# Software pipelining of the x input path: earlier load, hi/lo split and bias add of the next graphs, with the transposed activations moved to another buffer

A Trainium2 kernel in raw Bass, reviewed for correctness before it was run.

## The reference

~~~python
import numpy as np
import jax
import jax.numpy as jnp
def _softmax(x, axis=-1):
    return jax.nn.softmax(x, axis=axis)
def _gelu(x):
    return jax.nn.gelu(x, approximate=True)
def _silu(x):
    return jax.nn.silu(x)
def _sigmoid(x):
    return jax.nn.sigmoid(x)
def _layernorm(x, axis=-1, eps=1e-05):
    m = jnp.mean(x, axis=axis, keepdims=True)
    v = jnp.var(x, axis=axis, keepdims=True)
    return (x - m) / jnp.sqrt(v + eps)
def _scatter_add(tgt, idx, src, axis=0):
    return tgt.at[idx].add(src)
def _segment_sum(src, seg, n):
    return jax.ops.segment_sum(src, seg, n)
kernel_name = 'mk_adj_resnorm_d2_adj_r2_a84031'
def setup_inputs(seed: int=0):
    np.random.seed(seed)
    _w = jnp.asarray
    def _rec_inputs():
        import jax
        import jax.numpy as jnp
        _gk = jax.random.key(seed)
        x = -0.0003929 + 0.9999 * jax.random.normal(jax.random.fold_in(_gk, 1), (16, 512, 256), jnp.float32)
        _a = jax.random.bernoulli(jax.random.fold_in(_gk, 2), 0.015625, (16, 512, 512))
        _a = jnp.logical_or(_a, jnp.swapaxes(_a, -1, -2))
        _a = jnp.logical_or(_a, jnp.eye(512, dtype=bool))
        _af = _a.astype(jnp.float32)
        _af = _af * jax.random.uniform(jax.random.fold_in(_gk, 3), (16, 512, 512), jnp.float32, 0.05, 1)
        adj = _af
        return (x, adj)
    x, adj = _rec_inputs()
    def _L0_gnn_setup():
        import jax, jax.numpy as jnp
        import numpy as np
        B, N, F_IN, F_HID, F_OUT = (32, 512, 256, 256, 256)
        def _gcn_layer(x, adj, W, b):
            support = jnp.einsum('bnf,fh->bnh', x, W)
            return jnp.einsum('bnm,bmh->bnh', adj, support) + b
        key = jax.random.key(seed)
        ks = jax.random.split(key, 8)
        def xavier(k, fan_in, fan_out):
            bound = float(np.sqrt(6.0 / (fan_in + fan_out)))
            return jax.random.uniform(k, (fan_in, fan_out), jnp.float32, -bound, bound)
        return {'batch_graph': jax.random.normal(ks[0], (B, N, F_IN), jnp.float32), 'adj': jax.random.uniform(ks[1], (B, N, N), jnp.float32), 'W1': xavier(ks[2], F_IN, F_HID), 'b1': jnp.zeros((F_HID,), jnp.float32), 'W2': xavier(ks[3], F_HID, F_HID), 'b2': jnp.zeros((F_HID,), jnp.float32), 'W3': xavier(ks[4], F_HID, F_OUT), 'b3': jnp.zeros((F_OUT,), jnp.float32)}
    _L0_gnn_all = _L0_gnn_setup()
    _L0_gnn_in = {k: v for k, v in _L0_gnn_all.items() if k in ('W1', 'b1', 'W2', 'b2', 'W3', 'b3')}
    del _L0_gnn_all
    def _L1_gnn_setup():
        import jax, jax.numpy as jnp
        import numpy as np
        EMBED_DIM = 256
        NUM_HEADS = 8
        HEAD_DIM = EMBED_DIM // NUM_HEADS
        SCALE = HEAD_DIM ** (-0.5)
        B, S = (16, 512)
        key = jax.random.key(seed)
        ks = jax.random.split(key, 12)
        init = lambda k, shape: jax.random.normal(k, shape, dtype=jnp.float32) * EMBED_DIM ** (-0.5)
        return {'x': jax.random.normal(ks[0], (B, S, EMBED_DIM), dtype=jnp.float32), 'adj_matrix': jax.random.uniform(ks[1], (B, S, S), dtype=jnp.float32), 'bond_matrix': jax.random.uniform(ks[2], (B, S, S), dtype=jnp.float32), 'Wq': init(ks[3], (EMBED_DIM, EMBED_DIM)), 'bq': jnp.zeros((EMBED_DIM,), jnp.float32), 'Wk': init(ks[4], (EMBED_DIM, EMBED_DIM)), 'bk': jnp.zeros((EMBED_DIM,), jnp.float32), 'Wv': init(ks[5], (EMBED_DIM, EMBED_DIM)), 'bv': jnp.zeros((EMBED_DIM,), jnp.float32), 'Wo': init(ks[6], (EMBED_DIM, EMBED_DIM)), 'bo': jnp.zeros((EMBED_DIM,), jnp.float32), 'seq_len': S}
    _L1_gnn_all = _L1_gnn_setup()
    _L1_gnn_in = {k: v for k, v in _L1_gnn_all.items() if k in ('Wq', 'bq', 'Wk', 'bk', 'Wv', 'bv', 'Wo', 'bo')}
    del _L1_gnn_all
    return {'x': x, 'adj': adj, 'L0_gnn_W1': _L0_gnn_in['W1'], 'L0_gnn_b1': _L0_gnn_in['b1'], 'L0_gnn_W2': _L0_gnn_in['W2'], 'L0_gnn_b2': _L0_gnn_in['b2'], 'L0_gnn_W3': _L0_gnn_in['W3'], 'L0_gnn_b3': _L0_gnn_in['b3'], 'L1_gnn_Wq': _L1_gnn_in['Wq'], 'L1_gnn_bq': _L1_gnn_in['bq'], 'L1_gnn_Wk': _L1_gnn_in['Wk'], 'L1_gnn_bk': _L1_gnn_in['bk'], 'L1_gnn_Wv': _L1_gnn_in['Wv'], 'L1_gnn_bv': _L1_gnn_in['bv'], 'L1_gnn_Wo': _L1_gnn_in['Wo'], 'L1_gnn_bo': _L1_gnn_in['bo']}
def reference(x, adj, L0_gnn_W1, L0_gnn_b1, L0_gnn_W2, L0_gnn_b2, L0_gnn_W3, L0_gnn_b3, L1_gnn_Wq, L1_gnn_bq, L1_gnn_Wk, L1_gnn_bk, L1_gnn_Wv, L1_gnn_bv, L1_gnn_Wo, L1_gnn_bo):
    import jax
    import jax.numpy as jnp
    def _L0_gnn_ref(batch_graph, adj, W1, b1, W2, b2, W3, b3):
        import jax, jax.numpy as jnp
        import numpy as np
        B, N, F_IN, F_HID, F_OUT = (32, 512, 256, 256, 256)
        def _gcn_layer(x, adj, W, b):
            support = jnp.einsum('bnf,fh->bnh', x, W)
            return jnp.einsum('bnm,bmh->bnh', adj, support) + b
        x = jax.nn.relu(_gcn_layer(batch_graph, adj, W1, b1))
        x = jax.nn.relu(_gcn_layer(x, adj, W2, b2))
        out = _gcn_layer(x, adj, W3, b3)
        return out
    def _L1_gnn_ref(x, adj_matrix, bond_matrix, Wq, bq, Wk, bk, Wv, bv, Wo, bo, seq_len):
        import jax, jax.numpy as jnp
        import numpy as np
        EMBED_DIM = 256
        NUM_HEADS = 8
        HEAD_DIM = EMBED_DIM // NUM_HEADS
        SCALE = HEAD_DIM ** (-0.5)
        B, S = (16, 512)
        b = x.shape[0]
        def proj(W, bias):
            y = jnp.einsum('bse,fe->bsf', x, W) + bias
            return y.reshape(b, seq_len, NUM_HEADS, HEAD_DIM).transpose(0, 2, 1, 3)
        q, k, v = (proj(Wq, bq), proj(Wk, bk), proj(Wv, bv))
        scores = jnp.einsum('bhqd,bhkd->bhqk', q, k) * SCALE
        mask = (adj_matrix + bond_matrix)[:, None, :, :]
        scores = scores * mask
        attn = jax.nn.softmax(scores, axis=-1)
        ctx = jnp.einsum('bhqk,bhkd->bhqd', attn, v)
        ctx = ctx.transpose(0, 2, 1, 3).reshape(b, seq_len, EMBED_DIM)
        return jnp.einsum('bse,fe->bsf', ctx, Wo) + bo
    x = _layernorm(x + _L0_gnn_ref(x, adj, L0_gnn_W1, L0_gnn_b1, L0_gnn_W2, L0_gnn_b2, L0_gnn_W3, L0_gnn_b3), axis=-1)
    x = _layernorm(x + _L1_gnn_ref(x, adj, adj, L1_gnn_Wq, L1_gnn_bq, L1_gnn_Wk, L1_gnn_bk, L1_gnn_Wv, L1_gnn_bv, L1_gnn_Wo, L1_gnn_bo, 512), axis=-1)
    return x
_drawn_inputs = setup_inputs
def setup_inputs(seed=0):
    import zlib
    import numpy as np
    out = dict(_drawn_inputs(seed))
    spreads = {'L0_gnn_b1': (0.0, 0.1),
     'L0_gnn_b2': (0.0, 0.8),
     'L0_gnn_b3': (0.0, 2.0),
     'L1_gnn_bq': (0.0, 2.0),
     'L1_gnn_bk': (0.0, 2.0),
     'L1_gnn_bv': (0.0, 0.1),
     'L1_gnn_bo': (0.0, 0.1)}
    factors = {'L1_gnn_Wq': 8.0, 'L1_gnn_Wk': 8.0}
    for name, (base, spread) in spreads.items():
        noise = np.random.default_rng([zlib.crc32(name.encode()), seed]).standard_normal(out[name].shape)
        drawn = base * np.exp(spread * noise) if base else spread * noise
        out[name] = jnp.asarray(drawn.astype(out[name].dtype))
    for name, factor in factors.items():
        out[name] = (out[name] * factor).astype(out[name].dtype)
    return out
~~~

## The kernel before

This version passed the check below.

Parts that the change does not touch are left out, as marked.

~~~python
from contextlib import ExitStack
import numpy as np
import concourse.bass as bass
from concourse import mybir
F32 = mybir.dt.float32
F32R = mybir.dt.float32r
ALU = mybir.AluOpType
ACT = mybir.ActivationFunctionType
P = 128
HEADS = 8
EPS = 1e-5
ADJ_T, AX, H1, S2, H2, S3, OUT3, X_T, K0, Q0, V, K1, Q1 = 0, 4, 6, 8, 10, 12, 14, 18, 20, 21, 22, 24, 25
JOBS = 26
JOB_BANKS = 3
BANK = [j % JOB_BANKS for j in range(JOBS)]
PARTS = [2 if j in (AX, AX + 1, H2, H2 + 1) else 1 for j in range(JOBS)]
PLAN = {
    0: [(0, 0), (1, 0)], 1: [(2, 0), (3, 0)],
    2: [(AX, 0)], 3: [(AX, 1)], 4: [(AX + 1, 0)], 6: [(AX + 1, 1)],
    7: [(H1, 0)], 8: [(H1 + 1, 0)],
    10: [(S2, 0)], 11: [(S2 + 1, 0)],
    12: [(H2, 0)], 14: [(H2, 1)], 15: [(H2 + 1, 0)], 16: [(H2 + 1, 1)],
    18: [(S3, 0)], 19: [(S3 + 1, 0)],
    20: [(OUT3, 0)], 21: [(OUT3 + 1, 0)], 22: [(OUT3 + 2, 0)], 23: [(OUT3 + 3, 0)],
    25: [(X_T, 0), (X_T + 1, 0)],
    26: [(K0, 0)], 27: [(Q0, 0)], 28: [(V, 0)], 29: [(V + 1, 0)], 30: [(K1, 0)], 31: [(Q1, 0)],
}
assert [x for i in sorted(PLAN) for x in PLAN[i]] == [(j, k) for j in range(JOBS) for k in range(PARTS[j])]
RELU_JOBS = (H1, H1 + 1, H2, H2 + 1)
VECTOR_ONLY = (*range(OUT3, X_T), V, V + 1)
SCALAR_JOBS = [j for j in range(JOBS) if j not in VECTOR_ONLY]
EXP_LAG, TRANSPOSE_LAG = 1, 4
RINV_LAG, PV_LAG, CTX_LAG, WO_LAG, Y2_LAG, STATS2_LAG, NORM2_LAG = 6, 9, 9, 10, 11, 11, 12
NORM1_LAG = 1
DRAIN_SLOTS = NORM2_LAG - 3
def gcn_attention_kernel(nc, x, adj, W1, b1, W2, b2, W3, b3, Wq, bq, Wk, bk, Wv, bv, Wo, bo, out):
    B, N, F = x.shape
    NT, FC = N // P, F // P
    DH = F // HEADS
    GROUP = P // DH
    GROUPS = HEADS // GROUP
    SLOTS = HEADS * NT
    STEPS = SLOTS // GROUP
    TERMS = P // DH
    assert (NT, FC, DH, GROUP, GROUPS, TERMS) == (4, 2, 32, 4, 2, 4)
    SCORE_SCALE = 2.0 * DH ** -0.5
    STACK_DMAS = 2 * TERMS
    ACT_COPIES = 3
    x_v = x.rearrange("b (t p) f -> b p t f", p=P)
    adj_v = adj.rearrange("b (t p) m -> b p t m", p=P)
    out_v = out.rearrange("b (t p) f -> b p t f", p=P)
    with ExitStack() as ctx:
        def sb(name, shape, dt=F32):
            return ctx.enter_context(nc.sbuf_tensor(name, shape, dt))
        def sem(name):
            return ctx.enter_context(nc.semaphore(name))
        ident = sb("ident", [P, P])
        adj_in = sb("adj_in", [P, NT, N])
        mask = sb("mask", [P, NT, N])
        adjT = [sb(f"adjT_{k}", [P, NT, N], F32R) for k in "hl"]
        x_in = sb("x_in", [P, NT, F])
        xs = [sb(f"xs_{k}", [P, NT * F], F32R) for k in "hl"]
        xb = sb("xb", [P, NT, F])
        prod = [sb(f"prod_{k}", [P, NT * F], F32R) for k in "hl"]
        hid = sb("hid", [P, FC, N])
        hids = [sb(f"hids_{k}", [P, FC, N], F32R) for k in "hl"]
        y1 = sb("y1", [P, 2, 2, F])
        xn = sb("xn", [P, NT, F])
        res = sb("res", [P, NT, F])
        qk = {t: [sb(f"{t}_{k}", [P, GROUPS, N], F32R) for k in "hl"] for t in "qk"}
        stack = {t: sb(f"{t}_stack", [P, HEADS, N], F32R) for t in "qk"}
        v_new = sb("v_new", [P, NT, F])
# ... lines 73 to 79 left out
        out_sb = sb("out_sb", [P, 2, F])
        w_gcn = [sb(f"w_gcn_{k}", [P, 3, FC, F], F32R) for k in "hl"]
        w_qkv = [sb(f"w_qkv_{k}", [P, 3, FC, F], F32R) for k in "hl"]
        w_o = sb("w_o", [P, FC, F])
        b_cols = sb("b_cols", [P, 4, FC])
# ... lines 85 to 103 left out
        def ps(name):
            return ctx.enter_context(nc.psum_tensor(name, [P, N], F32))
# ... lines 106 to 135 left out
        def due(graph, per_graph, count):
            b, off = graph
            n = b * per_graph + (off * per_graph + count)
            return None if isinstance(n, int) and n <= 0 else n
        def held(eng, value):
            return eng.to_reg(value) if value is not None and not isinstance(value, int) else value
        def ago(b, slot, lag):
            return ((b, 0), slot - lag) if slot >= lag else ((b, -1), slot - lag + SLOTS)
        def iterations(eng, iteration, last_looped):
            iteration(-1)
            iteration(0)
            with eng.Fori(1, last_looped + 1) as b:
                iteration(b)
            for b in range(last_looped + 1, B):
                iteration(b)
            iteration(B)
        def slots(b):
            return range(DRAIN_SLOTS if isinstance(b, int) and b == B else SLOTS)
        def jobs_in(slot):
            return [j for j, part in PLAN.get(slot, []) if part == PARTS[j] - 1]
        def last_in_bank(j):
            return max(k if k < j else k - JOBS for k in range(JOBS) if k != j and BANK[k] == BANK[j])
        def scalar_count(j):
            return sum(k <= j for k in SCALAR_JOBS)
        def act_copies(slot):
            return ACT_COPIES * (slot // GROUP) + min(slot % GROUP, ACT_COPIES)
        def split_target(j):
            if j < AX:
                return [t[:, j, :] for t in adjT]
            if j < H1:
                return [t[:, (j - AX) * N:(j - AX + 1) * N] for t in prod]
            if S2 <= j < H2:
                return [t[:, (j - S2) * N:(j - S2 + 1) * N] for t in prod]
            if S3 <= j < OUT3:
                return [t[:, (j - S3) * N:(j - S3 + 1) * N] for t in prod]
            if X_T <= j < K0:
                return [t[:, (j - X_T) * N:(j - X_T + 1) * N] for t in xs]
            raise ValueError(j)
        block = ctx.enter_context(nc.Block())
        @block.sync
        def _(sp):
            for n, w in enumerate((W1, W2, W3, Wq, Wk, Wv, Wo)):
                sp.dma_start(staged[:, n, :, :], w.rearrange("(c p) f -> p c f", p=P)).then_inc(w_loaded, 16)
            sp.dma_start(x_in[:], x_v[0]).then_inc(x_loaded, 16)
            sp.dma_start(adj_in[:], adj_v[0]).then_inc(adj_loaded, 16)
            for n, v in enumerate((b1, b2, bq, bk)):
                sp.dma_start(b_staged[FC * (n % 2):FC * (n % 2 + 1), n // 2, :], v.rearrange("(c p) -> c p", p=P)).then_inc(w_loaded, 16)
            for n, v in enumerate((b3, bv, bo)):
                sp.dma_start(b_rows[:, n, :], v.partition_broadcast(P)).then_inc(w_loaded, 16)
            def load_inputs(b):
                graph = (b, 2)
                if not exists(graph):
                    return
                n = held(sp, due((b, 1), JOBS, ADJ_T + NT))
                sp.wait_ge(ident_ready, 1)
                sp.wait_ge(job_made, n)
                sp.dma_start(adj_in[:], adj_v[b + 2]).then_inc(adj_loaded, 16)
                n = held(sp, due((b, 1), NT, NT))
                sp.wait_ge(ident_ready, 1)
                sp.wait_ge(xb_ready, n)
                sp.dma_start(x_in[:], x_v[b + 2]).then_inc(x_loaded, 16)
            def load_mask(b, t):
                if exists((b, 1)):
                    if (n := held(sp, due((b, 0), SLOTS, SLOTS - (NT - 1 - t) * GROUP))) is not None:
                        sp.wait_ge(ident_ready, 1)
                        sp.wait_ge(masked_ready, n)
                    sp.dma_start(mask[:, t, :], adj_v[b + 1, :, t, :]).then_inc(mask_loaded[t], 16)
            def stack_group(b, g, t):
                if exists((b, 1)):
                    n = held(sp, due((b, 1), JOBS, {"k": (K0, K1), "q": (Q0, Q1)}[t][g] + 1))
                    sp.wait_ge(ident_ready, 1)
                    sp.wait_ge(job_done, n)
                    if (n := held(sp, due((b, 0), SLOTS, SLOTS // GROUPS * (g + 1)))) is not None:
                        sp.wait_ge(ident_ready, 1)
                        sp.wait_ge(scores_made, n)
                    for term in range(TERMS):
# ... lines 212 to 215 left out
            def copy_v(b, g):
                if exists((b, 1)):
                    n = held(sp, due((b, 1), JOBS, V + 2))
                    sp.wait_ge(ident_ready, 1)
                    sp.wait_ge(job_done, n)
                    if (n := held(sp, due((b, 0), STEPS, NT * (g + 1)))) is not None:
                        sp.wait_ge(ident_ready, 1)
                        sp.wait_ge(pv_made, n)
                    cols = slice(g * P, (g + 1) * P)
                    sp.dma_start(v_use[:, :, cols], v_new[:, :, cols]).then_inc(v_ready[g], 16)
            def store(graph, t):
                if exists(graph):
                    b, off = graph
                    n = held(sp, due(graph, NT, t + 1))
                    sp.wait_ge(ident_ready, 1)
                    sp.wait_ge(out_ready, n)
                    sp.dma_start(out_v[b + off, :, t, :], out_sb[:, t % 2, :]).then_inc(out_stored[t % 2], 16)
            def iteration(b):
                load_mask_of_previous = not isinstance(b, int) or b >= 0
                if load_mask_of_previous:
                    stack_group(b - 1, 1, "k")
                    store((b, -1), 1)
                    stack_group(b - 1, 1, "q")
                    load_mask(b - 1, NT - 1)
                    store((b, -1), 2)
                load_first = not isinstance(b, int) or b >= -1
                if load_first:
                    load_inputs(b)
                if load_mask_of_previous:
                    copy_v(b - 1, 1)
                    store((b, -1), 3)
                if isinstance(b, int) and b == B:
                    return
                load_mask(b, 0)
                load_mask(b, 1)
                stack_group(b, 0, "k")
                stack_group(b, 0, "q")
                load_mask(b, 2)
                store((b, 0), 0)
                copy_v(b, 0)
            iterations(sp, iteration, B - 3)
            for k in range(2):
                n = held(sp, due((B - 1, 0), 16 * NT // 2, 16 * NT // 2))
                sp.wait_ge(ident_ready, 1)
                sp.wait_ge(out_stored[k], n)
        @block.tensor
        def _(pe):
            def three(dst, lhs, rhs, chunks, part=0, parts=1, sources=None):
                for c in range(chunks // parts * part, chunks // parts * (part + 1)):
                    if sources is not None:
                        graph, of_chunk = sources
                        pe.wait_ge(job_done, due(graph, JOBS, of_chunk[c] + 1))
                    for i, j in ((0, 0), (0, 1), (1, 0)):
                        last = pe.matmul(dst, lhs(i, c), rhs(j, c), start=(c == 0 and i + j == 0),
                                         stop=(c == chunks - 1 and i == 1))
                return last
            x_part = [t[:].rearrange("p (t f) -> p t f", t=NT) for t in xs]
            xT_part = [t[:].rearrange("p (c n) -> p c n", c=FC) for t in xs]
            axT_part = [t[:].rearrange("p (c n) -> p c n", c=FC) for t in prod]
            sup_part = [t[:].rearrange("p (t f) -> p t f", t=NT) for t in prod]
            pe.wait_ge(w_loaded, 16 * 14)
            pe.wait_ge(ident_ready, 1)
            for n, bank in enumerate((*job_ps, score_ps[0])):
                for e in range(FC):
                    for c in range(FC):
                        last = pe.transpose(bank[:, (FC * e + c) * P:(FC * e + c + 1) * P],
                                            staged[:, 3 + n, c, e * P:(e + 1) * P], ident[:])
                last.then_inc(w_turned, 1)
            pe.transpose(score_ps[1][:, 0:2 * FC], b_staged[:, 0, :], ident[0:2 * FC, 0:2 * FC])
            pe.wait_ge(b_ordered, 1)
            pe.transpose(score_ps[1][:, 2 * FC:4 * FC], b_by_feature,
                         ident[0:2 * FC, 0:2 * FC]).then_inc(w_turned, 1)
            def job(b, j, part):
                graph = (b, 1)
                if not exists(graph):
                    return
                bank = job_ps[BANK[j]]
                if part == 0 and (n := due(graph, JOBS, last_in_bank(j) + 1)) is not None:
                    pe.wait_ge(job_done, n)
                if j == ADJ_T:
                    pe.wait_ge(adj_loaded, due(graph, 16, 16))
                by_chunk = {AX: (0, 1, 2, 3), H1: (AX, AX + 1), S2: (H1, H1 + 1), H2: (S2, S2, S2 + 1, S2 + 1),
                            S3: (H2, H2 + 1), OUT3: (S3, S3, S3 + 1, S3 + 1), K0: (X_T, X_T + 1)}.get(j)
                sources = None if by_chunk is None else (graph, by_chunk)
                if j < AX:
                    for t in range(NT):
                        last = pe.transpose(bank[:, t * P:(t + 1) * P],
                                            adj_in[:, t, j * P:(j + 1) * P], ident[:])
                elif j < H1:
                    if j == AX and part == 0:
                        pe.wait_ge(x_hi, due(graph, 1, 1))
                        pe.wait_ge(x_lo, due(graph, NT, NT))
                    f = j - AX
                    last = three(bank[:], lambda i, m: x_part[i][:, m, f * P:(f + 1) * P],
                                 lambda i, m: adjT[i][:, m, :], NT, part, PARTS[j], sources)
                elif j < S2:
                    f = j - H1
                    last = three(bank[:], lambda i, c: w_gcn[i][:, 0, c, f * P:(f + 1) * P],
                                 lambda i, c: axT_part[i][:, c, :], FC, sources=sources)
                elif j < H2 or S3 <= j < OUT3:
                    layer = 1 if j < H2 else 2
                    for t in range(2):
                        n = 2 * (j - (S2 if j < H2 else S3)) + t
                        last = three(bank[:, t * F:(t + 1) * F],
                                     lambda i, c: hids[i][:, c, n * P:(n + 1) * P],
                                     lambda i, c: w_gcn[i][:, layer, c, :], FC, sources=sources)
                elif j < S3:
                    f = j - H2
                    last = three(bank[:], lambda i, m: sup_part[i][:, m, f * P:(f + 1) * P],
                                 lambda i, m: adjT[i][:, m, :], NT, part, PARTS[j], sources)
                elif j < X_T:
                    n = j - OUT3
                    last = three(bank[:, 0:F],
                                 lambda i, m: adjT[i][:, m, n * P:(n + 1) * P],
                                 lambda i, m: sup_part[i][:, m, :], NT, sources=sources)
                elif j < K0:
                    if j == X_T:
                        pe.wait_ge(xn_ready, due(graph, NT, NT))
                    for t in range(NT):
                        last = pe.transpose(bank[:, t * P:(t + 1) * P],
                                            xn[:, t, (j - X_T) * P:(j - X_T + 1) * P], ident[:])
                elif j in (V, V + 1):
                    for t in range(2):
                        n = 2 * (j - V) + t
                        last = three(bank[:, t * F:(t + 1) * F],
                                     lambda i, c: xT_part[i][:, c, n * P:(n + 1) * P],
                                     lambda i, c: w_qkv[i][:, 2, c, :], FC)
                else:
                    g = 0 if j < V else 1
                    w = 0 if j in (Q0, Q1) else 1
                    last = three(bank[:], lambda i, c: w_qkv[i][:, w, c, g * P:(g + 1) * P],
                                 lambda i, c: xT_part[i][:, c, :], FC, sources=sources)
                if part == PARTS[j] - 1:
                    last.then_inc(job_made, 1)
            def scores(b, i):
                graph = (b, 0)
                if not exists(graph):
                    return
                step, h = divmod(i, GROUP)
                g, t = divmod(step, NT)
                if i % (SLOTS // GROUPS) == 0:
                    pe.wait_ge(stack_ready[g], due(graph, 16 * STACK_DMAS, 16 * STACK_DMAS))
                if (n := due(graph, SLOTS, i - 1)) is not None:
                    pe.wait_ge(masked_ready, n)
                head = GROUP * g + h
                pe.matmul(score_ps[i % 2][:], stack["q"][:, head, t * P:(t + 1) * P],
                          stack["k"][:, head, :], start=True, stop=True).then_inc(scores_made, 1)
            def turn(b, i):
# ... lines 364 to 367 left out
                if (k - 2) % GROUP < ACT_COPIES:
                    if (n := due(graph, ACT_COPIES * STEPS, act_copies(k - 1))) is not None:
                        pe.wait_ge(copied_act, n)
                else:
                    if (n := due(graph, STEPS, (k - 1) // GROUP)) is not None:
                        pe.wait_ge(copied_dve, n)
                for c in range(NT):
                    last = pe.transpose(turn_ps[k % 2][:, c * P:(c + 1) * P],
                                        probs[:, k % 4, c * P:(c + 1) * P], ident[:])
                last.then_inc(turned, 1)
            def context(b, i):
                if (i - PV_LAG) % GROUP:
# ... lines 380 to 401 left out
            def out_product(b, i):
# ... lines 403 to 410 left out
                for e in range(FC):
                    last = pe.matmul(wo_ps, ctxT[:, e, t, :], w_o[:, e, :], start=(e == 0), stop=(e == FC - 1))
                last.then_inc(wo_made, 1)
            def iteration(b):
                for i in slots(b):
                    scores(b, i)
# ... lines 417 to 424 left out
        def _(act):
            def copy_turned(b, i):
                graph, k = ago(b, i, TRANSPOSE_LAG)
                step, h = divmod(k, GROUP)
                if not exists(graph) or h >= ACT_COPIES:
                    return
                act.wait_ge(turned, due(graph, SLOTS, k + 1))
                if (n := due(graph, STEPS, step - 1)) is not None:
                    act.wait_ge(pv_made, n)
                act.activation(probsT[:, step % 2, h, :], turn_ps[k % 2][:], ACT.Copy).then_inc(copied_act, 1)
            def exponentials(b, i):
                graph, k = ago(b, i, EXP_LAG)
                if not exists(graph):
                    return
                step, h = divmod(k, GROUP)
                act.wait_ge(shift_ready, due(graph, SLOTS, k + 1))
                if (n := due(graph, SLOTS, k - 3)) is not None:
                    act.wait_ge(turned, n)
                if h == 0 and (n := due(graph, STEPS, step - 1)) is not None:
                    act.wait_ge(rinv_raw, n)
                act.activation(probs[:, k % 4, :], masked[:, k % 2, :], ACT.Exp, bias=shift[:, h:h + 1],
                               scale=SCORE_SCALE, accum_out=rowsum[:, step % 2, h:h + 1]).then_inc(probs_ready, 1)
            def job(b, j):
                graph = (b, 1)
                if not exists(graph) or j in VECTOR_ONLY:
                    return
                bank = job_ps[BANK[j]][:]
                act.wait_ge(job_made, due(graph, JOBS, j + 1))
                if j in RELU_JOBS:
                    layer, f = (0, j - H1) if j < S2 else (1, j - H2)
                    if (n := due(graph, JOBS, S2 if layer else H2 + 2 - JOBS)) is not None:
                        act.wait_ge(job_done, n)
                    act.activation(hid[:, f, :], bank, ACT.Relu, bias=b_cols[:, layer, f:f + 1]).then_inc(job_hi, 1)
                elif j in (K0, Q0, K1, Q1):
                    g = 0 if j < V else 1
                    t = "q" if j in (Q0, Q1) else "k"
                    if (n := due(graph, 16 * STACK_DMAS, 0)) is not None:
                        act.wait_ge(stack_ready[g], n)
                    act.activation(qk[t][0][:, g, :], bank, ACT.Identity,
                                   bias=b_cols[:, 2 + (t == "k"), g:g + 1]).then_inc(job_hi, 1)
                else:
                    act.activation(split_target(j)[0], bank, ACT.Copy).then_inc(job_hi, 1)
            def iteration(b):
                for i in slots(b):
                    copy_turned(b, i)
                    exponentials(b, i)
                    for j in jobs_in(i):
                        job(b, j)
            act.wait_ge(w_ready, 9)
            iterations(act, iteration, B - 2)
        @block.vector
        def _(dve):
            dve.wait_ge(w_loaded, 16 * 14)
            dve.tensor_copy(b_by_feature.rearrange("n (d h) -> n d h", h=GROUP),
                            b_staged[:, 1, :].rearrange("n (h d) -> n d h", h=GROUP)).then_inc(b_ordered, 1)
            dve.tensor_copy(w_gcn[0][:], staged[:, 0:3, :, :]).then_inc(w_hi, 1)
            dve.wait_ge(w_hi, 1)
            dve.tensor_tensor(w_gcn[1][:], staged[:, 0:3, :, :], w_gcn[0][:].bitcast(F32),
                              ALU.subtract).then_inc(w_ready, 1)
            for n, bank in enumerate((*job_ps, score_ps[0])):
                turned_w = bank[:].rearrange("p (e f) -> p e f", e=FC)
                dve.wait_ge(w_turned, n + 1)
                for e in range(FC if n < 3 else 0):
# ... lines 488 to 498 left out
            def mask_scores(b, i):
# ... lines 500 to 505 left out
                loaded = held(dve, due(graph, 16, 16))
                dve.wait_ge(ident_ready, 1)
                dve.wait_ge(scores_made, made)
                if used is not None:
                    dve.wait_ge(probs_ready, used)
                if i % GROUP == 0 and i < SLOTS // GROUPS:
                    dve.wait_ge(mask_loaded[t], loaded)
# ... lines 513 to 561 left out
            def moments2(b, i):
# ... lines 563 to 565 left out
                g, t = divmod(k // GROUP, NT)
                if not exists(graph) or g != GROUPS - 1:
                    return
                dve.wait_ge(y2_ready, due(graph, NT, t + 1))
                dve.bn_stats(stats2[:, t % 2, :], y2[:, t % 2, :]).then_inc(stats2_ready, 1)
                n = held(dve, due(graph, NT, t + 1))
                dve.wait_ge(ident_ready, 1)
                dve.wait_ge(stats2_ready, n)
                dve.bn_aggr(mv2[:, t % 2, :], stats2[:, t % 2, :]).then_inc(mv2_ready, 1)
            def normalise2(b, i):
                if (i - NORM2_LAG) % GROUP:
                    return
                graph, k = ago(b, i, NORM2_LAG)
                g, t = divmod(k // GROUP, NT)
                if not exists(graph) or g != GROUPS - 1:
                    return
                dve.wait_ge(rstd2_ready, due(graph, NT, t + 1))
                if (n := due(graph, 16 * NT // 2, 16 * (t // 2))) is not None:
                    dve.wait_ge(out_stored[t % 2], n)
                dve.tensor_scalar(out_sb[:, t % 2, :], y2[:, t % 2, :], mv2[:, t % 2, 0:1], rstd2[:, t % 2, 0:1],
                                  ALU.subtract, ALU.mult).then_inc(out_ready, 1)
            def split_x(b):
                graph = (b, 1)
                if exists(graph):
                    dve.wait_ge(x_loaded, due(graph, 16, 16))
                    if (n := due(graph, JOBS, 0)) is not None:
                        dve.wait_ge(job_made, n)
                    dve.tensor_copy(xs[0][:], x_in[:].rearrange("p t f -> p (t f)")).then_inc(x_hi, 1)
            def job(b, j):
                graph = (b, 1)
                if not exists(graph):
                    return
                bank = job_ps[BANK[j]][:]
                if j in VECTOR_ONLY:
                    dve.wait_ge(job_made, due(graph, JOBS, j + 1))
                else:
                    dve.wait_ge(job_hi, due(graph, len(SCALAR_JOBS), scalar_count(j)))
                if j in RELU_JOBS:
                    f = j - (H1 if j < S2 else H2)
                    order = (H1, H1 + 1, H2, H2 + 1).index(j)
                    dve.tensor_copy(hids[0][:, f, :], hid[:, f, :]).then_inc(hid_hi, 1)
                    dve.wait_ge(hid_hi, due(graph, len(RELU_JOBS), order + 1))
                    dve.tensor_tensor(hids[1][:, f, :], hid[:, f, :], hids[0][:, f, :].bitcast(F32),
                                      ALU.subtract).then_inc(job_done, 1)
                elif j in (K0, Q0, K1, Q1):
                    g = 0 if j < V else 1
                    t = "q" if j in (Q0, Q1) else "k"
                    dve.scalar_tensor_tensor(out=qk[t][1][:, g, :], in0=bank,
                                             scalar=b_cols[:, 2 + (t == "k"), g:g + 1],
                                             in1=qk[t][0][:, g, :].bitcast(F32),
                                             op0=ALU.add, op1=ALU.subtract).then_inc(job_done, 1)
                elif j in (V, V + 1):
                    for g in range(GROUPS):
                        if (n := due(graph, 16, 0)) is not None:
# ... lines 620 to 623 left out
                else:
                    hi, lo = split_target(j)
                    dve.tensor_tensor(lo, bank, hi.bitcast(F32), ALU.subtract).then_inc(job_done, 1)
            def residual1(b, t):
                graph = (b, 1)
                if not exists(graph):
                    return
                a, k = divmod(t, 2)
                dve.wait_ge(job_made, due(graph, JOBS, OUT3 + t + 1))
                dve.wait_ge(xb_ready, due(graph, NT, t + 1))
                dve.tensor_tensor(y1[:, a, k, :], job_ps[BANK[OUT3 + t]][:, 0:F], xb[:, t, :],
                                  ALU.add).then_inc(job_done, 1)
                dve.wait_ge(job_done, due(graph, JOBS, OUT3 + t + 1))
                dve.bn_stats(stats1[:, a, k, :], y1[:, a, k, :]).then_inc(stats1_ready, 1)
                n = held(dve, due(graph, NT, t + 1))
                dve.wait_ge(ident_ready, 1)
                dve.wait_ge(stats1_ready, n)
                dve.bn_aggr(mv1[:, a, k, :], stats1[:, a, k, :]).then_inc(mv1_ready, 1)
            def normalise1(b, a):
# ... lines 643 to 645 left out
                dve.wait_ge(rstd1_ready, due(graph, 2, a + 1))
                if (n := due(graph, NT, 0)) is not None:
                    dve.wait_ge(res_ready, n)
                for t in range(2):
                    dve.tensor_scalar(xn[:, 2 * a + t, :], y1[:, a, t, :], mv1[:, a, t, 0:1],
                                      rstd1[:, a, t:t + 1], ALU.subtract, ALU.mult).then_inc(xn_ready, 1)
            def iteration(b):
                for i in slots(b):
                    mask_scores(b, i)
                    if i == 0:
                        split_x(b)
                    for a in range(2):
                        if OUT3 + 2 * a + 1 in jobs_in(i - NORM1_LAG):
                            normalise1(b, a)
                    for j in jobs_in(i):
                        if OUT3 <= j < X_T:
                            residual1(b, j - OUT3)
                    copy_turned(b, i)
                    reciprocals(b, i)
                    normalise_context(b, i)
                    residual2(b, i)
                    for j in jobs_in(i):
                        if not OUT3 <= j < X_T:
                            job(b, j)
                    moments2(b, i)
                    normalise2(b, i)
            iterations(dve, iteration, B - 2)
        @block.gpsimd
        def _(pool):
            pool.memset(ident[:], 0.0).then_inc(ident_zero, 1)
            pool.memset(minus_half[:], -0.5).then_inc(ident_zero, 1)
            pool.wait_ge(ident_zero, 2)
            pool.affine_select(out=ident[:], in_=ident[:], compare_op=ALU.not_equal, fill=1.0, base=0,
                               pattern=[[-1, P]], channel_multiplier=1).then_inc(ident_ready, 1)
            def shifts(b, i):
                graph = (b, 0)
                if exists(graph):
                    h = i % GROUP
                    n = held(pool, due(graph, SLOTS, i + 1))
                    pool.wait_ge(ident_ready, 1)
                    pool.wait_ge(masked_ready, n)
                    pool.tensor_scalar(shift[:, h:h + 1], rowmax[:, h:h + 1], -SCORE_SCALE, None,
                                       ALU.mult).then_inc(shift_ready, 1)
            def lo_of_x(b, t):
                graph = (b, 1)
                if exists(graph):
                    pool.wait_ge(x_hi, due(graph, 1, 1))
                    cols = slice(t * F, (t + 1) * F)
                    pool.tensor_tensor(xs[1][:, cols], x_in[:, t, :], xs[0][:, cols].bitcast(F32),
                                       ALU.subtract).then_inc(x_lo, 1)
            def x_with_bias(b, t):
                graph = (b, 1)
                if exists(graph):
                    if (n := due(graph, JOBS, X_T - JOBS)) is not None:
                        pool.wait_ge(job_done, n)
                    pool.tensor_tensor(xb[:, t, :], x_in[:, t, :], b_rows[:, 0, :], ALU.add).then_inc(xb_ready, 1)
            def residual(b, t):
                graph = (b, 0)
                if exists(graph):
                    pool.wait_ge(xn_ready, due(graph, NT, NT))
                    if (n := due(graph, NT, 0)) is not None:
                        pool.wait_ge(y2_ready, n)
                    pool.tensor_tensor(res[:, t, :], xn[:, t, :], b_rows[:, 2, :], ALU.add).then_inc(res_ready, 1)
            def rstd_1(b, a):
                graph = (b, 1)
                if exists(graph):
                    n = held(pool, due(graph, NT, 2 * a + 2))
                    pool.wait_ge(ident_ready, 1)
                    pool.wait_ge(mv1_ready, n)
                    pool.tensor_scalar(ve1[:, a, :], mv1[:, a, :, 1], EPS, None, ALU.add).then_inc(ve1_ready, 1)
                    pool.wait_ge(ve1_ready, due(graph, 2, a + 1))
                    pool.tensor_tensor(rstd1[:, a, :], ve1[:, a, :], minus_half[:], ALU.pow).then_inc(rstd1_ready, 1)
            def rstd_2(b, i):
                if (i - STATS2_LAG) % GROUP:
                    return
                graph, k = ago(b, i, STATS2_LAG)
                g, t = divmod(k // GROUP, NT)
                if not exists(graph) or g != GROUPS - 1:
                    return
                n = held(pool, due(graph, NT, t + 1))
                pool.wait_ge(ident_ready, 1)
                pool.wait_ge(mv2_ready, n)
                pool.tensor_scalar(ve2[:, t % 2, :], mv2[:, t % 2, 1:2], EPS, None, ALU.add).then_inc(ve2_ready, 1)
                pool.wait_ge(ve2_ready, due(graph, NT, t + 1))
                pool.tensor_tensor(rstd2[:, t % 2, :], ve2[:, t % 2, :], minus_half[:, 0:1],
                                   ALU.pow).then_inc(rstd2_ready, 1)
            def iteration(b):
                for i in slots(b):
                    shifts(b, i)
                    rstd_2(b, i)
                    if i < 2:
                        lo_of_x(b, 2 * i)
                        lo_of_x(b, 2 * i + 1)
                    elif 4 <= i < 8:
                        x_with_bias(b, i - 4)
                    elif 9 <= i < 13:
                        residual(b, i - 9)
                    for a in range(2):
                        if OUT3 + 2 * a + 1 in jobs_in(i):
                            rstd_1(b, a)
            pool.wait_ge(w_loaded, 16 * 14)
            iterations(pool, iteration, B - 2)
_INS = ["x", "adj", "L0_gnn_W1", "L0_gnn_b1", "L0_gnn_W2", "L0_gnn_b2", "L0_gnn_W3", "L0_gnn_b3",
        "L1_gnn_Wq", "L1_gnn_bq", "L1_gnn_Wk", "L1_gnn_bk", "L1_gnn_Wv", "L1_gnn_bv", "L1_gnn_Wo", "L1_gnn_bo"]
def kernel(**inputs):
    import concourse.bacc as _bacc
    from concourse.bass_utils import run_bass_kernel_spmd as _run
    nc = _bacc.Bacc("TRN2", target_bir_lowering=False, num_devices=1)
    arrays, args = {}, []
    for name in _INS:
        a = np.ascontiguousarray(inputs[name])
        arrays[f"in_{name}"] = a
        args.append(nc.dram_tensor(f"in_{name}", a.shape, mybir.dt.from_np(a.dtype), kind="ExternalInput").ap())
    out = nc.dram_tensor("out", inputs["x"].shape, F32, kind="ExternalOutput").ap()
# ... lines 760 to 763 left out
~~~

## The change

The change prepares x one graph further ahead. During iteration b, ScalarE makes the high part of graph b+2 in two halves, GpSimd makes the low part and the x-plus-bias tile, and SP then loads x of graph b+3. The transposed normalised activations move from `xs` into `hids`, which frees `xs` early enough for the next split. The aim is to take the split off VectorE and spread the GpSimd work over quieter slots, so that the first aggregation of each graph finds its operand ready.

~~~diff
--- before.py
+++ after.py
@@ -31,8 +31,10 @@
 SCALAR_JOBS = [j for j in range(JOBS) if j not in VECTOR_ONLY]
 EXP_LAG, TRANSPOSE_LAG = 1, 4
 RINV_LAG, PV_LAG, CTX_LAG, WO_LAG, Y2_LAG, STATS2_LAG, NORM2_LAG = 6, 9, 9, 10, 11, 11, 12
 NORM1_LAG = 1
+SPLIT_X_SLOTS, LO_OF_X_SLOTS = (9, 13), (11, 14, 17, 18)
+RESIDUAL_SLOTS, X_WITH_BIAS_SLOTS = (6, 10, 12, 15), (25, 26, 27, 29)
 DRAIN_SLOTS = NORM2_LAG - 3
 def gcn_attention_kernel(nc, x, adj, W1, b1, W2, b2, W3, b3, Wq, bq, Wk, bk, Wv, bv, Wo, bo, out):
     B, N, F = x.shape
     NT, FC = N // P, F // P
@@ -58,9 +60,9 @@
         adj_in = sb("adj_in", [P, NT, N])
         mask = sb("mask", [P, NT, N])
         adjT = [sb(f"adjT_{k}", [P, NT, N], F32R) for k in "hl"]
         x_in = sb("x_in", [P, NT, F])
-        xs = [sb(f"xs_{k}", [P, NT * F], F32R) for k in "hl"]
+        xs = [sb(f"xs_{k}", [P, NT, F], F32R) for k in "hl"]
         xb = sb("xb", [P, NT, F])
         prod = [sb(f"prod_{k}", [P, NT * F], F32R) for k in "hl"]
         hid = sb("hid", [P, FC, N])
         hids = [sb(f"hids_{k}", [P, FC, N], F32R) for k in "hl"]
@@ -168,9 +170,9 @@
                 return [t[:, (j - S2) * N:(j - S2 + 1) * N] for t in prod]
             if S3 <= j < OUT3:
                 return [t[:, (j - S3) * N:(j - S3 + 1) * N] for t in prod]
             if X_T <= j < K0:
-                return [t[:, (j - X_T) * N:(j - X_T + 1) * N] for t in xs]
+                return [t[:, j - X_T, :] for t in hids]
             raise ValueError(j)
         block = ctx.enter_context(nc.Block())
         @block.sync
         def _(sp):
@@ -181,20 +183,21 @@
             for n, v in enumerate((b1, b2, bq, bk)):
                 sp.dma_start(b_staged[FC * (n % 2):FC * (n % 2 + 1), n // 2, :], v.rearrange("(c p) -> c p", p=P)).then_inc(w_loaded, 16)
             for n, v in enumerate((b3, bv, bo)):
                 sp.dma_start(b_rows[:, n, :], v.partition_broadcast(P)).then_inc(w_loaded, 16)
-            def load_inputs(b):
-                graph = (b, 2)
-                if not exists(graph):
-                    return
-                n = held(sp, due((b, 1), JOBS, ADJ_T + NT))
-                sp.wait_ge(ident_ready, 1)
-                sp.wait_ge(job_made, n)
-                sp.dma_start(adj_in[:], adj_v[b + 2]).then_inc(adj_loaded, 16)
-                n = held(sp, due((b, 1), NT, NT))
-                sp.wait_ge(ident_ready, 1)
-                sp.wait_ge(xb_ready, n)
-                sp.dma_start(x_in[:], x_v[b + 2]).then_inc(x_loaded, 16)
+            def load_adj(b):
+                if exists((b, 2)):
+                    n = held(sp, due((b, 1), JOBS, ADJ_T + NT))
+                    sp.wait_ge(ident_ready, 1)
+                    sp.wait_ge(job_made, n)
+                    sp.dma_start(adj_in[:], adj_v[b + 2]).then_inc(adj_loaded, 16)
+            def load_x(b):
+                if exists((b, 3)):
+                    for used in (x_lo, xb_ready):
+                        n = held(sp, due((b, 2), NT, NT))
+                        sp.wait_ge(ident_ready, 1)
+                        sp.wait_ge(used, n)
+                    sp.dma_start(x_in[:], x_v[b + 3]).then_inc(x_loaded, 16)
             def load_mask(b, t):
                 if exists((b, 1)):
                     if (n := held(sp, due((b, 0), SLOTS, SLOTS - (NT - 1 - t) * GROUP))) is not None:
                         sp.wait_ge(ident_ready, 1)
@@ -237,11 +240,9 @@
                     store((b, -1), 1)
                     stack_group(b - 1, 1, "q")
                     load_mask(b - 1, NT - 1)
                     store((b, -1), 2)
-                load_first = not isinstance(b, int) or b >= -1
-                if load_first:
-                    load_inputs(b)
+                load_adj(b)
                 if load_mask_of_previous:
                     copy_v(b - 1, 1)
                     store((b, -1), 3)
                 if isinstance(b, int) and b == B:
@@ -252,9 +253,11 @@
                 stack_group(b, 0, "q")
                 load_mask(b, 2)
                 store((b, 0), 0)
                 copy_v(b, 0)
-            iterations(sp, iteration, B - 3)
+                load_x(b)
+            load_x(-2)
+            iterations(sp, iteration, B - 4)
             for k in range(2):
                 n = held(sp, due((B - 1, 0), 16 * NT // 2, 16 * NT // 2))
                 sp.wait_ge(ident_ready, 1)
                 sp.wait_ge(out_stored[k], n)
@@ -268,10 +271,8 @@
                     for i, j in ((0, 0), (0, 1), (1, 0)):
                         last = pe.matmul(dst, lhs(i, c), rhs(j, c), start=(c == 0 and i + j == 0),
                                          stop=(c == chunks - 1 and i == 1))
                 return last
-            x_part = [t[:].rearrange("p (t f) -> p t f", t=NT) for t in xs]
-            xT_part = [t[:].rearrange("p (c n) -> p c n", c=FC) for t in xs]
             axT_part = [t[:].rearrange("p (c n) -> p c n", c=FC) for t in prod]
             sup_part = [t[:].rearrange("p (t f) -> p t f", t=NT) for t in prod]
             pe.wait_ge(w_loaded, 16 * 14)
             pe.wait_ge(ident_ready, 1)
@@ -302,12 +303,12 @@
                         last = pe.transpose(bank[:, t * P:(t + 1) * P],
                                             adj_in[:, t, j * P:(j + 1) * P], ident[:])
                 elif j < H1:
                     if j == AX and part == 0:
-                        pe.wait_ge(x_hi, due(graph, 1, 1))
+                        pe.wait_ge(x_hi, due(graph, 2, 2))
                         pe.wait_ge(x_lo, due(graph, NT, NT))
                     f = j - AX
-                    last = three(bank[:], lambda i, m: x_part[i][:, m, f * P:(f + 1) * P],
+                    last = three(bank[:], lambda i, m: xs[i][:, m, f * P:(f + 1) * P],
                                  lambda i, m: adjT[i][:, m, :], NT, part, PARTS[j], sources)
                 elif j < S2:
                     f = j - H1
                     last = three(bank[:], lambda i, c: w_gcn[i][:, 0, c, f * P:(f + 1) * P],
@@ -337,15 +338,15 @@
                 elif j in (V, V + 1):
                     for t in range(2):
                         n = 2 * (j - V) + t
                         last = three(bank[:, t * F:(t + 1) * F],
-                                     lambda i, c: xT_part[i][:, c, n * P:(n + 1) * P],
+                                     lambda i, c: hids[i][:, c, n * P:(n + 1) * P],
                                      lambda i, c: w_qkv[i][:, 2, c, :], FC)
                 else:
                     g = 0 if j < V else 1
                     w = 0 if j in (Q0, Q1) else 1
                     last = three(bank[:], lambda i, c: w_qkv[i][:, w, c, g * P:(g + 1) * P],
-                                 lambda i, c: xT_part[i][:, c, :], FC, sources=sources)
+                                 lambda i, c: hids[i][:, c, :], FC, sources=sources)
                 if part == PARTS[j] - 1:
                     last.then_inc(job_made, 1)
             def scores(b, i):
                 graph = (b, 0)
@@ -463,14 +464,26 @@
                     act.activation(qk[t][0][:, g, :], bank, ACT.Identity,
                                    bias=b_cols[:, 2 + (t == "k"), g:g + 1]).then_inc(job_hi, 1)
                 else:
                     act.activation(split_target(j)[0], bank, ACT.Copy).then_inc(job_hi, 1)
+            def split_x(b, k):
+                graph = (b, 2)
+                if exists(graph):
+                    act.wait_ge(x_loaded, due(graph, 16, 16))
+                    if (n := due((b, 1), JOBS, AX + 2)) is not None:
+                        act.wait_ge(job_made, n)
+                    half = slice(2 * k, 2 * k + 2)
+                    act.activation(xs[0][:, half, :], x_in[:, half, :], ACT.Copy).then_inc(x_hi, 1)
             def iteration(b):
                 for i in slots(b):
                     copy_turned(b, i)
                     exponentials(b, i)
+                    if i in SPLIT_X_SLOTS:
+                        split_x(b, SPLIT_X_SLOTS.index(i))
                     for j in jobs_in(i):
                         job(b, j)
+            for k in range(2):
+                split_x(-2, k)
             act.wait_ge(w_ready, 9)
             iterations(act, iteration, B - 2)
         @block.vector
         def _(dve):
@@ -583,15 +596,8 @@
                 if (n := due(graph, 16 * NT // 2, 16 * (t // 2))) is not None:
                     dve.wait_ge(out_stored[t % 2], n)
                 dve.tensor_scalar(out_sb[:, t % 2, :], y2[:, t % 2, :], mv2[:, t % 2, 0:1], rstd2[:, t % 2, 0:1],
                                   ALU.subtract, ALU.mult).then_inc(out_ready, 1)
-            def split_x(b):
-                graph = (b, 1)
-                if exists(graph):
-                    dve.wait_ge(x_loaded, due(graph, 16, 16))
-                    if (n := due(graph, JOBS, 0)) is not None:
-                        dve.wait_ge(job_made, n)
-                    dve.tensor_copy(xs[0][:], x_in[:].rearrange("p t f -> p (t f)")).then_inc(x_hi, 1)
             def job(b, j):
                 graph = (b, 1)
                 if not exists(graph):
                     return
@@ -651,10 +657,8 @@
                                       rstd1[:, a, t:t + 1], ALU.subtract, ALU.mult).then_inc(xn_ready, 1)
             def iteration(b):
                 for i in slots(b):
                     mask_scores(b, i)
-                    if i == 0:
-                        split_x(b)
                     for a in range(2):
                         if OUT3 + 2 * a + 1 in jobs_in(i - NORM1_LAG):
                             normalise1(b, a)
                     for j in jobs_in(i):
@@ -686,18 +690,17 @@
                     pool.wait_ge(masked_ready, n)
                     pool.tensor_scalar(shift[:, h:h + 1], rowmax[:, h:h + 1], -SCORE_SCALE, None,
                                        ALU.mult).then_inc(shift_ready, 1)
             def lo_of_x(b, t):
-                graph = (b, 1)
+                graph = (b, 2)
                 if exists(graph):
-                    pool.wait_ge(x_hi, due(graph, 1, 1))
-                    cols = slice(t * F, (t + 1) * F)
-                    pool.tensor_tensor(xs[1][:, cols], x_in[:, t, :], xs[0][:, cols].bitcast(F32),
+                    pool.wait_ge(x_hi, due(graph, 2, t // 2 + 1))
+                    pool.tensor_tensor(xs[1][:, t, :], x_in[:, t, :], xs[0][:, t, :].bitcast(F32),
                                        ALU.subtract).then_inc(x_lo, 1)
             def x_with_bias(b, t):
-                graph = (b, 1)
+                graph = (b, 2)
                 if exists(graph):
-                    if (n := due(graph, JOBS, X_T - JOBS)) is not None:
+                    if (n := due((b, 1), JOBS, X_T)) is not None:
                         pool.wait_ge(job_done, n)
                     pool.tensor_tensor(xb[:, t, :], x_in[:, t, :], b_rows[:, 0, :], ALU.add).then_inc(xb_ready, 1)
             def residual(b, t):
                 graph = (b, 0)
@@ -732,19 +735,22 @@
             def iteration(b):
                 for i in slots(b):
                     shifts(b, i)
                     rstd_2(b, i)
-                    if i < 2:
-                        lo_of_x(b, 2 * i)
-                        lo_of_x(b, 2 * i + 1)
-                    elif 4 <= i < 8:
-                        x_with_bias(b, i - 4)
-                    elif 9 <= i < 13:
-                        residual(b, i - 9)
+                    if i in LO_OF_X_SLOTS:
+                        lo_of_x(b, LO_OF_X_SLOTS.index(i))
+                    if i in X_WITH_BIAS_SLOTS:
+                        x_with_bias(b, X_WITH_BIAS_SLOTS.index(i))
+                    if i in RESIDUAL_SLOTS:
+                        residual(b, RESIDUAL_SLOTS.index(i))
                     for a in range(2):
                         if OUT3 + 2 * a + 1 in jobs_in(i):
                             rstd_1(b, a)
             pool.wait_ge(w_loaded, 16 * 14)
+            for t in range(NT):
+                lo_of_x(-2, t)
+            for t in range(NT):
+                x_with_bias(-2, t)
             iterations(pool, iteration, B - 2)
 _INS = ["x", "adj", "L0_gnn_W1", "L0_gnn_b1", "L0_gnn_W2", "L0_gnn_b2", "L0_gnn_W3", "L0_gnn_b3",
         "L1_gnn_Wq", "L1_gnn_bq", "L1_gnn_Wk", "L1_gnn_bk", "L1_gnn_Wv", "L1_gnn_bv", "L1_gnn_Wo", "L1_gnn_bo"]
 def kernel(**inputs):
~~~

## The check

The check is the build for the chip, then a run in the instruction-level simulator with its race detector on. The run must end, and the outputs must be finite and agree with the reference within bounds. The ways it can end:

A. it passes
B. a data race: two accesses to the same memory (SBUF, PSUM or DRAM) that nothing orders, a PSUM bank conflict among them
C. a semaphore race: a wait that different increments can meet, or an increment or clear that is not ordered with a wait and can change what the wait sees
D. deadlock or hang: instructions wait on each other for ever, whether the build finds the cycle, the simulator stops, or the run times out
E. NaN or inf turns up in an output or on the way
F. wrong values: finite, but they differ from the reference by more than the check allows
G. a read of memory that was never written or still holds another tile's data, or an access out of bounds
H. the build refuses the kernel: no space, an operand or instruction that the hardware rules do not allow, or a check of the builder such as low-precision accumulation
I. the chip stops the program with an error

## The review, before the run

`exists` is in a part that is left out. Its use fixes its meaning: it is a Python test, so it can only reject integer values of b and must accept the loop variable of `eng.Fori(1, last_looped + 1)`. That is why SP looped to `B - 3` while it touched `(b, 2)`, and why the change lowers it to `B - 4` now that `load_x` touches `(b, 3)`.

**Loop bounds (least trusted place).** B is 16.
- ScalarE now runs `split_x` on `graph = (b, 2)`, and GpSimd runs `lo_of_x` and `x_with_bias` on `(b, 2)`. Both still end with `iterations(act, iteration, B - 2)` and `iterations(pool, iteration, B - 2)`.
- Their loops therefore cover b = 1..14, and at b = 14 the graph is 16, which does not exist.
- In that trip `act.wait_ge(x_loaded, due(graph, 16, 16))` asks for 16·14 + 2·16 + 16 = 272.
- SP loads x once in the prologue, then through `load_x(-2)` up to `load_x(12)`. That is 16 loads, so `x_loaded` stops at 256.
- ScalarE stops for ever at slot 9 of iteration 14, before the exponentials of slot 10.
- GpSimd stops at slot 11 at the latest, on `x_hi` ≥ 33 when only 32 increments exist.
- Without exponentials, `probs_ready` stalls the transposes and the masking. SP then waits on `out_ready` and `out_stored`, and nothing releases the ring.
- Both bounds would have to be `B - 3`, so that trip 14 is unrolled and `exists((14, 2))` is false.

**Prologue.** `split_x(-2, k)` waits for `x_loaded` 16, and its `job_made` target is −20, so it is dropped. `lo_of_x(-2, t)` waits for `x_hi` 1 or 2. `load_x(-2)` waits for `x_lo` 4 and `xb_ready` 4. There is no cycle.

**x_in.** ScalarE and GpSimd read it. SP reloads it after `x_lo` and `xb_ready` of the previous graph are complete. The ScalarE read is covered through `x_hi`, which GpSimd waited on. Safe.

**xs.** ScalarE overwrites `xs[0]` after `job_made` reaches AX+2 of the previous graph. PE had waited for that graph's `x_hi` and all four `x_lo` before AX. `xs[1]` is ordered behind `x_hi`. Safe.

**hids.** The X_T writes wait for `job_made` of X_T, which PE issues after S3, the last earlier reader. The next graph's H1 writes follow `job_hi`, which follows PE's H1 and so comes after K, Q and V. The layout `[P, FC, N]` matches the old `p (c n)` view. Safe.

**xb.** `x_with_bias` waits for `job_done` 18 of graph b+1, which is the last `residual1` read. `residual1` of the next graph finds `xb_ready` set an iteration earlier. Safe.

**res.** `residual` at slot 6 waits for `y2_ready` of the previous graph, whose last increment comes at VectorE slot 7. The visible VectorE dependencies there need only earlier work from GpSimd, so this stalls without a cycle. The last residual, at slot 15, comes before `normalise1` at slot 22.

**SP order.** `load_x(b)` waits on GpSimd slot 29 of the same iteration, and no SP command behind it is needed to reach that slot. Safe. The `load_adj` guard is right for −1, 14, 15 and 16.

**Counts.** `x_hi` is 2 per graph and PE waits `due(graph, 2, 2)`. `x_lo` and `xb_ready` are 4 per graph. All agree for graphs that exist.

**Numerics and space.** A ScalarE Copy into F32R is already used for other splits, and the low part is taken against the stored high part. Sizes do not change. No PSUM access is added.

Everything closes up to trip 14, and the only way out there would be an `exists` that knows the range of a loop variable. The separate bounds per engine argue against that.

Chances: A 4, B 2, C 1, D 90, E 0, F 1, G 1, H 1, I 0.

Forecast: D.

## The result

The version deadlocked.

~~~text
DeadlockException: Deadlock detected!
simulate(): machine quiescent with 15 timeline(s) still parked — deadlock:
  core 0 I-1854: parked on DeviceAcquire { device: Engine { engine: PE, component: WAIT_STAGE }, role: OTHER, parts: DeviceParts { mask: 65535, mode: 0 } }
  core 0 I-1854: parked on SemWait { wait: SyncWait { sync_type: semaphore, id: 137, ant_name: Some("copied_act"), wait_mode: sem_ge_reg, wait_value: None, wait_reg: Some("PE_tmp_1851") }, receive_overhead_ns: 29 }
  core 0 I-1855: parked on DeviceAcquire { device: Engine { engine: PE, component: WAIT_STAGE }, role: OTHER, parts: DeviceParts { mask: 65535, mode: 0 } }
  core 0 I-1856: parked on DeviceAcquire { device: Engine { engine: PE, component: WAIT_STAGE }, role: OTHER, parts: DeviceParts { mask: 65535, mode: 0 } }
  core 0 I-1857: parked on DeviceAcquire { device: Engine { engine: PE, component: WAIT_STAGE }, role: OTHER, parts: DeviceParts { mask: 65535, mode: 0 } }
  core 0 I-1860: parked on DeviceAcquire { device: Engine { engine: PE, component: WAIT_STAGE }, role: OTHER, parts: DeviceParts { mask: 65535, mode: 0 } }
  core 0 I-3345: parked on SemWait { wait: SyncWait { sync_type: semaphore, id: 107, ant_name: Some("x_loaded"), wait_mode: sem_ge_reg, wait_value: None, wait_reg: Some("Activation_tmp_3342") }, receive_overhead_ns: 4 }
  core 0 I-4419: parked on SemWait { wait: SyncWait { sync_type: semaphore, id: 124, ant_name: Some("job_hi"), wait_mode: sem_ge_reg, wait_value: None, wait_reg: Some("DVE_tmp_4416") }, receive_overhead_ns: 7 }
  core 0 I-4421: parked on DeviceAcquire { device: Engine { engine: DVE, component: WAIT_STAGE }, role: OTHER, parts: DeviceParts { mask: 65535, mode: 0 } }
  core 0 I-443: parked on SemWait { wait: SyncWait { sync_type: semaphore, id: 133, ant_name: Some("masked_ready"), wait_mode: sem_ge_imm, wait_value: Some(468), wait_reg: None }, receive_overhead_ns: 0 }
  core 0 I-5355: parked on SemWait { wait: SyncWait { sync_type: semaphore, id: 133, ant_name: Some("masked_ready"), wait_mode: sem_ge_reg, wait_value: None, wait_reg: Some("Pool_tmp_5351") }, receive_overhead_ns: 35 }
  core 0 I-5714: parked on DeviceAcquire { device: Engine { engine: Pool, component: WAIT_STAGE }, role: OTHER, parts: DeviceParts { mask: 65535, mode: 0 } }
  The program has branches, so an instruction said to be still to come may never run.
  Core 0: ACT is stuck at I-3345 (EventSemaphore, just before kernel.py:475): x_loaded (Sem107) is 256 and must be >= 272. Everything found on this core that adds to it has run; SP I-336 (DMACopy, kernel.py:199) is the last in program order.
[cut]
~~~

## The repair

A later version passed the same check. Against the failing version:

~~~diff
--- before.py
+++ after.py
@@ -478,19 +478,19 @@
                     copy_turned(b, i)
                     exponentials(b, i)
                     if i in SPLIT_X_SLOTS:
                         split_x(b, SPLIT_X_SLOTS.index(i))
                     for j in jobs_in(i):
                         job(b, j)
             for k in range(2):
                 split_x(-2, k)
             act.wait_ge(w_ready, 9)
-            iterations(act, iteration, B - 2)
+            iterations(act, iteration, B - 3)
         @block.vector
         def _(dve):
             dve.wait_ge(w_loaded, 16 * 14)
             dve.tensor_copy(b_by_feature.rearrange("n (d h) -> n d h", h=GROUP),
                             b_staged[:, 1, :].rearrange("n (h d) -> n d h", h=GROUP)).then_inc(b_ordered, 1)
             dve.tensor_copy(w_gcn[0][:], staged[:, 0:3, :, :]).then_inc(w_hi, 1)
             dve.wait_ge(w_hi, 1)
             dve.tensor_tensor(w_gcn[1][:], staged[:, 0:3, :, :], w_gcn[0][:].bitcast(F32),
                               ALU.subtract).then_inc(w_ready, 1)
@@ -744,19 +744,19 @@
                         residual(b, RESIDUAL_SLOTS.index(i))
                     for a in range(2):
                         if OUT3 + 2 * a + 1 in jobs_in(i):
                             rstd_1(b, a)
             pool.wait_ge(w_loaded, 16 * 14)
             for t in range(NT):
                 lo_of_x(-2, t)
             for t in range(NT):
                 x_with_bias(-2, t)
-            iterations(pool, iteration, B - 2)
+            iterations(pool, iteration, B - 3)
 _INS = ["x", "adj", "L0_gnn_W1", "L0_gnn_b1", "L0_gnn_W2", "L0_gnn_b2", "L0_gnn_W3", "L0_gnn_b3",
         "L1_gnn_Wq", "L1_gnn_bq", "L1_gnn_Wk", "L1_gnn_bk", "L1_gnn_Wv", "L1_gnn_bv", "L1_gnn_Wo", "L1_gnn_bo"]
 def kernel(**inputs):
     import concourse.bacc as _bacc
     from concourse.bass_utils import run_bass_kernel_spmd as _run
     nc = _bacc.Bacc("TRN2", target_bir_lowering=False, num_devices=1)
     arrays, args = {}, []
     for name in _INS:
         a = np.ascontiguousarray(inputs[name])
~~~

## Which parts matter

Each of these was run through the same check:

- only the part of the repair at lines 487 to 487 (from `iterations(act, iteration, B - 2)`) of the failing version: deadlocked, as before
- only the part of the repair at lines 753 to 753 (from `iterations(pool, iteration, B - 2)`) of the failing version: deadlocked, as before

## Why

**The fault.** The change moved the split from VectorE to ScalarE, and it moved the split and GpSimd's work on x one graph further ahead. `split_x`, `lo_of_x` and `x_with_bias` now serve `graph = (b, 2)`, where the old versions served `(b, 1)`. The runtime loops that run them kept their bounds: `iterations(act, iteration, B - 2)` and `iterations(pool, iteration, B - 2)`.

`iterations` opens `eng.Fori(1, last_looped + 1)`. With B = 16 both loops therefore cover b = 1..14. One body is emitted for every trip, so the test on `graph` cannot drop the work in trip 14, although graph 16 does not exist. The body of `exists` is left out, but the message bears this out: the wait was emitted and reached.

**The arithmetic of the message.** `act.wait_ge(x_loaded, due(graph, 16, 16))` asks for 16·b + 2·16 + 16 = 16·b + 48. The value 272 gives b = 14.

On the other side, SP loads x once before its helpers, once in `load_x(-2)`, and then in iterations -1 to 12. That is 16 loads of 16 counts, or 256. The tool reports exactly this: "x_loaded (Sem107) is 256 and must be >= 272", with everything that adds to it already run.

**The rest of the machine.** No cycle starts this. In SP's code the last load of x ends iteration 12. SP itself is parked later, on `masked_ready` 468. That equals 14·32 + 20, the target of `load_mask(14, 0)`. Nothing behind that point loads x again.

ScalarE stops in `split_x` at slot 9 of trip 14, after that slot's `copy_turned` and `exponentials`. The others are downstream of it:
- VectorE waits on `job_hi`. The next job in `PLAN` is S2 at slot 10, whose ScalarE half lies behind the stuck wait.
- PE waits on `copied_act`, which ScalarE increments in `copy_turned`.
- GpSimd waits on `masked_ready`, its wait in `shifts`, which VectorE feeds.

**The repair.** Both bounds become `B - 3`. The loops then cover 1..13, whose furthest graph is 15. Trip 14 is unrolled with an integer b, so `exists` can reject `(14, 2)` at build time.

Neither line is enough alone; each half alone deadlocked. With only the GpSimd line, ScalarE still waits for 272. With only the ScalarE line, GpSimd's trip 14 still runs `lo_of_x`. That waits for `x_hi` 2·14 + 4 + 1 = 33, while two halves for each of 16 graphs give 32. The messages of those two runs are not shown, so their exact stopping points rest on the code.

The repair is a cure: it removes work for a graph that does not exist, and the full version passed. VectorE keeps `B - 2` rightly, since its furthest visible graph is `(b, 1)`. SP's `B - 4` was already right for `load_x` and `(b, 3)`. The move of the transposed activations into `hids`, the slot tables and the new `x_in` ordering have nothing to do with the fault; the repair leaves them all alone.

## On a chip

Yes, the kernel would hang: ScalarE would wait for a semaphore value that no remaining instruction can produce. This rests on the code's counts and on the Trainium skill's page "Debugging Trainium Hangs", which names unsatisfiable semaphore waits as a usual cause of kernel hangs; no chip run is shown.

## The review in hindsight

The review was right in letter, line and number. The step that decided it was pairing each helper's graph offset with its engine's loop bound: "Both still end with" the old `B - 2`, so b = 14 reaches graph 16 and asks for 272 against 256. It also named both bounds and the value `B - 3`, and the runs of the single halves bear that out.

The account of the secondary stalls was loose. It said "`probs_ready` stalls the transposes and the masking" and that SP waits on `out_ready` and `out_stored`. The tool shows PE on `copied_act`, VectorE on `job_hi`, and SP and GpSimd on `masked_ready`. The order within a slot would have shown part of this. ScalarE's slot 10 holds the S2 job that VectorE waits for, and GpSimd runs `shifts` before `lo_of_x`, so the `x_hi` 33 wait was not where it parked. None of this touches the cause.

## What to carry to other kernels

When work is moved to a later graph in a software pipeline, recheck the last trip of every runtime loop that now runs it, engine by engine: the largest loop index plus the offset must still name an existing item. A Python-time guard cannot drop work for one trip of a loop whose body is emitted once. Count the producer's total increments and compare them with the wait's target in the last looped trip. Expect several engines to need the same correction; here fixing either one alone still deadlocked.
